# A change to a kernel

A Trainium2 kernel in raw Bass. Each change is traced through the code before it is run; then its result is given, and at the end why.

## The inputs

The reference program's inputs, by name, type and shape:

~~~text
x: float32 [32, 128, 128]
ctx_1024: float32 [32, 128, 128]
L0_attn_w_in: float32 [384, 128]
L0_attn_b_in: float32 [384]
L0_attn_w_out: float32 [128, 128]
L0_attn_b_out: float32 [128]
L0_xattn_wq: float32 [1024, 128]
L0_xattn_wk: float32 [1024, 128]
L0_xattn_wv: float32 [1024, 128]
L0_xattn_wo: float32 [128, 1024]
L0_ffn_up: float32 [8, 256, 128]
L0_ffn_gate: float32 [8, 256, 128]
L0_ffn_down: float32 [8, 128, 256]
L0_ffn_router: float32 [8, 128]
L0_ffn_w_up_s: float32 [256, 128]
L0_ffn_w_gate_s: float32 [256, 128]
L0_ffn_w_down_s: float32 [128, 256]
~~~

## The kernel

This version passes the check below. Parts that the changes do not touch are left out, as marked.

~~~python
from contextlib import ExitStack
import concourse.bass as bass
from concourse import mybir
F32 = mybir.dt.float32
BF16 = mybir.dt.bfloat16
U32 = mybir.dt.uint32
ALU = mybir.AluOpType
ACT = mybir.ActivationFunctionType
AX = mybir.AxisListType
NB = 32
NH = 16
NE = 8
S_SELF = float(8.0 ** -0.5)
S_X = 0.125
CHUNKS = [19, 13]
DEPTH = 4
SINP = [0, 0, 0, 0]
LEAD = {"A": 1.3, "B1": -2.5, "B2": -1, "C": -1.2, "D": 0, "E": 0.15, "F": 0, "tile": 2.4, "rate": 0.5}
TILES = [n + 7 for n in CHUNKS]
NT = sum(TILES)
def on(*args, **kw):
    return args, kw
def op_activation(e, *x, **k):
    return e.activation(*x, **k)
def op_bn_aggr(e, *x, **k):
    return e.bn_aggr(*x, **k)
def op_bn_stats(e, *x, **k):
    return e.bn_stats(*x, **k)
def op_matmul(e, *x, **k):
    return e.matmul(*x, **k)
def op_max(e, *x, **k):
    return e.max(*x, **k)
def op_max_index(e, *x, **k):
    return e.max_index(*x, **k)
def op_memset(e, *x, **k):
    return e.memset(*x, **k)
def op_reciprocal(e, *x, **k):
    return e.reciprocal(*x, **k)
def op_scalar_tensor_tensor(e, *x, **k):
    return e.scalar_tensor_tensor(*x, **k)
def op_tensor_copy(e, *x, **k):
    return e.tensor_copy(*x, **k)
def op_tensor_reduce(e, *x, **k):
    return e.tensor_reduce(*x, **k)
def op_tensor_scalar(e, *x, **k):
    return e.tensor_scalar(*x, **k)
def op_tensor_tensor(e, *x, **k):
    return e.tensor_tensor(*x, **k)
def op_transpose(e, *x, **k):
    return e.transpose(*x, **k)
def op_load_expert(e, at, index_g, index_d):
    at.append(e.value_load(index_g, min_val=0, max_val=7 * 512))
    at.append(e.value_load(index_d, min_val=0, max_val=7 * 256))
def op_matmul_expert(e, out, lhsT, table, at):
    return e.matmul(out, lhsT, table[:, bass.ds(at[0], 512)], start=True, stop=True)
def op_matmul_expert2(e, out, lhs, table, at):
    e.matmul(out, lhs[:, 0, :], table[:, bass.ds(at[1], 128)], start=True, stop=False)
    return e.matmul(out, lhs[:, 1, :], table[:, bass.ds(at[1] + 128, 128)], start=False, stop=True)
def op_dma_start(e, *x):
    return e.dma_start(*x)
def op_scatter(e, out, index, in_):
    return e.indirect_dma_start(out=out, out_offset=bass.IndirectOffsetOnAxis(ap=index, axis=0), in_=in_,
                                in_offset=None)
def op_gather(e, out, in_, index):
    return e.indirect_dma_start(out=out, out_offset=None, in_=in_,
                                in_offset=bass.IndirectOffsetOnAxis(ap=index, axis=0))
def size(ap):
    n = 1
    for k in ap.shape[1:]:
        n *= k
    return n
def pe_ns(fn, x, k):
# ... lines 73 to 80 left out
    if fn is op_transpose:
        return n * (0.84 if w.dtype == F32 else 0.42)
    ns = n / 2.4 * (4 if w.dtype == F32 else 1)
    return ns * {32: 0.35, 64: 0.63}.get(out.shape[0], 1)
def dve_ns(fn, x, k):
    n = max(size(a) for a in (*x[0:2], k.get("out"), k.get("in0")) if hasattr(a, "shape"))
    return (105 if fn is op_reciprocal else 65) + 1.05 * n
def act_ns(fn, x, k):
    return 53 + 0.83 * size(x[0]) + (93 if "accum_out" in k else 0) + (93 if "bias" in k else 0)
def pool_ns(fn, x, k):
    return 210 + (1.98 if size(x[0]) < 512 or x[-1] is ALU.add else 1.55) * size(x[0])
DMA_NS = 2400
def when(toks):
    t = 0
    for k in toks:
        if isinstance(k, Ring):
            s = k.next()
            t = max(t, when(s.free) if s else 1e9)
        elif isinstance(k, (list, set)) or (isinstance(k, tuple) and (not k or isinstance(k[0], tuple))):
            t = max(t, when(k))
        elif k:
            t = max(t, k[2])
    return t
class Queue:
    def __init__(self, sem, cost, lag):
        self.sem, self.n, self.ops, self.seen, self.cost, self.lag, self.clock = sem, 0, [], {}, cost, lag, 0
    def wait(self, *toks):
        for t in toks:
            if t is None:
                continue
            if isinstance(t, list):
                self.wait(*t)
                continue
            sem, val, _ = t
            if self.seen.get(id(sem), 0) < val:
                self.seen[id(sem)] = val
                self.ops.append(lambda e, sem=sem, val=val: e.wait_ge(sem, val))
    def do(self, fn, what, *toks, sig=True):
        self.wait(*toks)
        self.clock = max(self.clock, when(toks)) + self.cost(fn, *what)
        if not sig:
            self.ops.append(lambda e: fn(e, *what[0], **what[1]))
            return None
        self.n += 1
        self.ops.append(lambda e: fn(e, *what[0], **what[1]).then_inc(self.sem, 1))
        return (self.sem, self.n, self.clock + self.lag)
    def dma(self, stream, out, in_, *toks):
        return self.dma_by(op_dma_start, stream, on(out, in_), *toks)
    def dma_by(self, fn, stream, what, *toks):
        self.wait(*toks)
        stream[1] += 16
        self.clock = max(self.clock, when(toks)) + (450 if fn is op_dma_start else 1000)
        self.ops.append(lambda e: fn(e, *what[0]).then_inc(stream[0], 16))
        return (stream[0], stream[1], self.clock + DMA_NS)
class Slot:
    def __init__(self, ap, i):
        self.ap, self.i, self.free, self.held = ap, i, [], False
    def release(self, *toks):
        self.free = list(toks)
        self.held = False
class Ring:
    def __init__(self, aps):
        self.slots, self.at = [Slot(a, i) for i, a in enumerate(aps)], 0
    def next(self):
        n = len(self.slots)
        for i in range(n):
            s = self.slots[(self.at + i) % n]
            if not s.held:
                return s
        return None
    def take(self):
        s = self.next()
        assert s, f"all buffers are held: {self.slots[0].ap}"
        self.at = (s.i + 1) % len(self.slots)
        s.held = True
        return s, s.free
class Banks(Ring):
    def next(self):
        return min((s for s in self.slots if not s.held), key=lambda s: when(s.free), default=None)
def build(nc, A):
    ctx = ExitStack()
    with ctx:
        def sb(name, shape, dt=F32):
            return ctx.enter_context(nc.sbuf_tensor(name, shape, dt))
        def sem(name):
            return ctx.enter_context(nc.semaphore(name))
        def stream(name):
            return [sem(name), 0]
        pe, dve, act, pool, sp = (Queue(sem(f"q_{n}"), cost, lag) for n, cost, lag in (
            ("pe", pe_ns, 200), ("dve", dve_ns, 140), ("act", act_ns, 180), ("pool", pool_ns, 90), ("sp", None, 0)))
        P = ctx.enter_context(nc.psum_tensor("P", [128, 8, 512], F32))
        bank = [P[:, k, :] for k in range(8)]
        ps = Banks(bank)
        ident = sb("ident", [128, 128])
        identb = sb("identb", [128, 128], BF16)
        cos = sb("cos", [128, 128])
        sin = sb("sin", [128, 128])
        mask = sb("mask", [128, 128], BF16)
        iota = sb("iota", [128, 8])
# ... lines 180 to 184 left out
        OH = sb("OH", [128, NB, NE], BF16)
# ... lines 186 to 193 left out
        woutT = sb("woutT", [128, 128])
        wqT = sb("wqT", [128, 8, 128])
        wkT = sb("wkT", [128, 8, 128])
        wvT = sb("wvT", [128, 8, 128])
        woT = sb("woT", [128, 8, 128])
# ... lines 199 to 203 left out
        def staged(parts):
            s, free = stage.take()
            st = stage_stream[(stage.at - 1) % 4]
            for dst, src in parts:
                t = sp.dma(st, dst(s.ap), src, *free)
            return s, t
        stage_stream = [stream(f"d_st{i}") for i in range(4)]
        d_c = stream("d_c")
        for dst, src in ((ident, A["ident"]), (cos, A["cos"]), (sin, A["sin"]), (iota, A["iota"]),
                         (bqk, A["bqk"]), (bv, A["bvb"]),
                         (bo, A["bob"]), (steps, A["steps"]), (tri[:, :, :].rearrange("p a b -> p (a b)"), A["tri"])):
            t_c = sp.dma(d_c, dst[:, :], src)
        t_z = pool.do(op_memset, on(zero[:, :], 0.0))
        t_on = pool.do(op_memset, on(ones[:, :], 1.0))
        d_zero = stream("d_zero")
        t_idb = dve.do(op_tensor_copy, on(identb[:, :], ident[:, :]), t_c)
        t_nh = pool.do(op_memset, on(nhalf[:, :], -0.5))
        maskf, free = stage.take()
        st = stage_stream[(stage.at - 1) % 4]
        t = sp.dma(st, maskf.ap[:, 0, :], A["mask"])
        t_mask = dve.do(op_tensor_copy, on(mask[:, :], maskf.ap[:, 0, :]), t)
        maskf.release(t_mask)
        upf, free = stage.take()
        st = stage_stream[(stage.at - 1) % 4]
        t = sp.dma(st, upf.ap[:, 0, :], A["upper"])
        t_up = dve.do(op_tensor_copy, on(upper[:, :], upf.ap[:, 0, :]), t)
        upf.release(t_up)
        flip = [0]
        def evac(out, in_, *toks):
            flip[0] ^= 1
            if flip[0]:
                return dve.do(op_tensor_copy, on(out, in_), *toks)
            return act.do(op_activation, on(out, in_, ACT.Copy), *toks)
        def turn(s, t, n, outs, rows=128):
            done = []
            for b0 in range(0, n, 4):
                k = min(4, n - b0)
                p, pf = ps.take()
                for j in range(k):
                    tt = pe.do(op_transpose, on(p.ap[:, j * 128:j * 128 + rows],
                                                          s.ap[0:rows, b0 + j, :], ident[0:rows, 0:rows]),
                               t, t_c, *pf, sig=(j == k - 1))
                    pf = []
                ts = []
                for n_, (o, i) in enumerate(outs(b0, k, p.ap)):
                    if n_:
                        flip[0] ^= 1
                    ts.append(evac(o, i, tt))
                p.release(*ts)
                done += ts
                last = tt
            s.release(last)
            return done
        def v3(ap, k):
            return ap[:, 0:k * 128].rearrange("p (a n) -> p a n", a=k)
        W = {}
        def setup_a():
            s, t = staged([(lambda a: a[:, 0:3, :], A["L0_attn_w_in"].rearrange("(a p) d -> p a d", p=128)),
                           (lambda a: a[:, 3, :], A["L0_attn_w_out"])])
            W["a"] = turn(s, t, 4, lambda b0, k, p: [
                (winT[:, 0:256].rearrange("p (j d h) -> p j h d", j=2, d=8),
                 p[:, 0:256].rearrange("p (j h d) -> p j h d", j=2, d=8)),
                (winT[:, 256:384], p[:, 256:384]), (woutT[:, :], p[:, 384:512])])
            yield [ps]
            for name, dst in (("L0_xattn_wk", wkT), ("L0_xattn_wq", wqT)):
                src = A[name].rearrange("(t h f e) d -> h e f t d", t=8, h=2, e=2)
                s, t = staged([(lambda a, q=2 * h + e: a[32 * q:32 * q + 32, :, :], src[h, e])
                               for h in range(2) for e in range(2)])
                W[name] = turn(s, t, 8, lambda b0, k, p, dst=dst: [(dst[:, b0:b0 + 4, :], v3(p, 4))])
                yield [ps]
            s, t = staged([(lambda a: a[:, :, :], A["L0_xattn_wv"].rearrange("(t p) d -> p t d", p=128))])
            W["wv"] = turn(s, t, 8, lambda b0, k, p: [(wvT[:, b0:b0 + 4, :], v3(p, 4))])
            yield [ps]
            s, t = staged([(lambda a: a[:, :, :], A["L0_xattn_wo"].rearrange("o (t p) -> o t p", p=128))])
            W["wo"] = turn(s, t, 8, lambda b0, k, p: [(woT[:, b0:b0 + 4, :], v3(p, 4))])
            yield [ps]
        def setup_f():
# ... lines 281 to 283 left out
            W["f"] = []
            for half in range(2):
                for q, name in ((0, "L0_ffn_gate"), (1, "L0_ffn_up")):
                    src = A[name][4 * half:4 * half + 4].rearrange("e (t p) c -> p (e t) c", p=128)
                    s, t = staged([(lambda a: a[:, :, :], src)])
                    W["f"] += turn(s, t, 8, lambda b0, k, p, q=q, half=half: [
                        (wgu[:, 4 * half + b0 // 2:4 * half + b0 // 2 + 2, 256 * q:256 * q + 256],
                         p[:, :].rearrange("p (e n) -> p e n", e=2))])
                    yield [ps]
                src = A["L0_ffn_down"][4 * half:4 * half + 4].rearrange("e c (t h) -> c e t h", t=2)
                s, t = staged([(lambda a: a[:, :, :].rearrange("p (e t) h -> p e t h", t=2), src)])
                W["f"] += turn(s, t, 8, lambda b0, k, p, half=half: [
                    (wd[:, 4 * half + b0 // 2:4 * half + b0 // 2 + 2, :, :].rearrange("p e t n -> p (e t) n"), v3(p, 4))])
                yield [ps]
            s, t = staged([(lambda a: a[:, 0:2, :], A["L0_ffn_w_gate_s"].rearrange("(t p) c -> p t c", p=128)),
                           (lambda a: a[:, 2:4, :], A["L0_ffn_w_up_s"].rearrange("(t p) c -> p t c", p=128)),
                           (lambda a: a[:, 4:6, :], A["L0_ffn_w_down_s"].rearrange("c (t h) -> c t h", t=2))])
            def outs(b0, k, p):
                if b0 == 0:
                    return [(wgu[:, NE, :], p[:, :])]
                return [(wd[:, NE, :, :], v3(p, 2))]
            W["f"] += turn(s, t, 6, outs)
            yield ()
        xs = Ring([sb(f"x{i}", [128, 128]) for i in range(3)])
        d_x = [stream(f"d_x{i}") for i in range(3)]
        cs = Ring([sb(f"cx{i}", [128, 128]) for i in range(2)])
        d_cx = [stream(f"d_cx{i}") for i in range(2)]
        xab = Ring([sb(f"xab{i}", [128, 128]) for i in range(5)])
# ... lines 312 to 321 left out
        QS = Ring([sb(f"QS{i}", [75, NH, 128], BF16) for i in range(3)])
        KS = [sb(f"KS{i}", [75, NH, 128], BF16) for i in range(3)]
# ... lines 324 to 326 left out
        PS = Ring([sb(f"PS{i}", [128, 4, 128]) for i in range(4)])
# ... lines 328 to 335 left out
        t12 = Ring([sb(f"t12_{i}", [128, 4, 128]) for i in range(4)])
        rot = Ring([sb(f"rot{i}", [128, 2, 8, 128]) for i in range(2)])
        V = Ring([sb(f"V{i}", [128, NH, 64]) for i in range(2)])
        mxs = Ring([sb(f"mxs{i}", [128, 16]) for i in range(2)])
        mx = Ring([sb(f"mx{i}", [128, 16]) for i in range(8)])
        PX = Ring([sb(f"PX{i}", [128, 4, 128]) for i in range(3)])
        PT = Ring([sb(f"PT{i}", [128, 4, 128]) for i in range(3)])
# ... lines 343 to 375 left out
        def load(b, key, ring, st, name):
            s, free = ring.take()
            i = s.i
            loads[key, b] = (s, sp.dma(st[i], s.ap[:, :], A[name][b], *free))
        def norm(x_ap, out, *toks):
            s, free = st6.take()
            a = dve.do(op_bn_stats, on(s.ap[:, 0:6], x_ap), *toks, *free)
            a = dve.do(op_bn_aggr, on(s.ap[:, 6:8], s.ap[:, 0:6]), a)
            a = dve.do(op_tensor_scalar, on(s.ap[:, 8:9], s.ap[:, 7:8], 1e-5, None, ALU.add), a)
            a = pool.do(op_tensor_tensor, on(s.ap[:, 9:10], s.ap[:, 8:9], nhalf[:, :], ALU.pow), a, t_nh)
            yield a
            o, free = out
            a = dve.do(op_tensor_scalar, on(o, x_ap, s.ap[:, 6:7], s.ap[:, 9:10], ALU.subtract, ALU.mult),
                       a, *free)
            s.release(a)
            return a
        def transp(src, dst, toks, ring):
            p, pf = ring.take()
            a = pe.do(op_transpose, on(p.ap[:, 0:128], src, ident[:, :]), *toks, *pf)
            d, df = dst
            c = evac(d, p.ap[:, 0:128], a, *df)
            p.release(c)
            return a, c
        ST = {}
        passed = set()
        def stage_a(b):
# ... lines 402 to 447 left out
            K = KS[i]
            Z = A["z_qk"]
            ts = sp.dma(d_zs[b % 2], Z[b].rearrange("j m p t -> p j m t"), pt.ap[:, :, :, :], a)
            for g in range(3):
                for m in range(3):
                    sp.dma(d_sk[i], Q.ap[24 * g + 8 * m:24 * g + 8 * m + 8, :, :],
                           Z[b, 0, g].rearrange("(d h) t -> d h t", d=8), ts, *Qf)
                td = sp.dma(d_sk[i], K[24 * g:24 * g + 24, :, :],
                            Z[b, 1].rearrange("m (d h) t -> (m d) h t", d=8), ts, t_ks, *Qf)
            pt.release(ts)
            ST["A", b] = (xa, t2, vp, tv, Q, K, td)
        def stage_b1(b):
            xa, t2, vp, tv, Q, K, td = ST["A", b]
            yield [td, ps]
            m, mf = mxs.take()
            for g in range(4):
                p, pf = ps.take()
                for c in range(4):
                    h = 4 * g + c
                    t = pe.do(op_matmul, on(p.ap[:, c * 128:c * 128 + 128], Q.ap[0:72, h, :],
                                                           K[0:72, h, :], start=True, stop=True),
                              td, *pf, sig=(c == 3))
                    pf = []
                yield t
# ... lines 472 to 477 left out
            f = nmf[b % 2]
            a = dve.do(op_tensor_scalar, on(f[:, 0, :], m.ap[:, :], -1.0, None, ALU.mult), t, *nf)
            m.release(a)
            a = dve.do(op_tensor_copy, on(n.ap[:, 0, :], f[:, 0, :]), a)
            a = dve.do(op_tensor_tensor, on(f[:, 1, :], f[:, 0, :], n.ap[:, 0, :], ALU.subtract), a)
            a = dve.do(op_tensor_copy, on(n.ap[:, 1, :], f[:, 1, :]), a)
            a = dve.do(op_tensor_tensor, on(n.ap[:, 2, :], f[:, 1, :], n.ap[:, 1, :], ALU.subtract), a)
            yield [a, ps]
            p, pf = ps.take()
            pb = p.ap[0:48, 0:64].bitcast(BF16)
            a = pe.do(op_transpose, on(pb, n.ap[:, :, :].rearrange("p a h -> p (a h)"), identb[:, :]),
                      a, t_idb, *pf)
            c = act.do(op_activation, on(nmT[b % 2][:, :], pb, ACT.Copy), a, ST.get(("nmT", b % 2)))
            p.release(c)
            n.release(a)
            t = sp.dma(d_zn[b % 2], A["z_nm"][b], nmT[b % 2][:, :], c)
            tn = sp.dma(d_nm[b % 2], Q.ap[72:75, :, :], A["z_nm"][b].rearrange("(j h) t -> j h t", j=3), t)
            ST["nmT", b % 2] = t
            ST["B1", b] = tn
        def stage_b2(b):
            xa, t2, vp, tv, Q, K, td = ST["A", b]
            tn = ST["B1", b]
            yield [tn, ps]
            prev = []
            for g in range(4):
                p, pf = ps.take()
                for c in range(4):
                    h = 4 * g + c
                    t = pe.do(op_matmul, on(p.ap[:, c * 128:c * 128 + 128], K[0:75, h, :], Q.ap[0:75, h, :],
                                            start=True, stop=True), tn, *pf, sig=(c == 3))
                if g == 3:
                    Q.release(t)
                yield t
                s, sf = PS.take()
                te = act.do(op_activation, on(s.ap[:, :, :].rearrange("p h q -> p (h q)"), p.ap, ACT.Exp,
                                              scale=S_SELF), t, *sf)
                p.release(te)
                prev.append((s, te))
                yield [te, ps] if g == 3 else [ps]
            o, of = ps.take()
            for g in range(4):
                s, te = prev[g]
                for c in range(4):
                    h = 4 * g + c
                    tp = pe.do(op_matmul, on(o.ap[32 * c:32 * c + 32, g * 128:(g + 1) * 128], vp.ap[:, h, :],
                                             s.ap[:, c, :], start=True, stop=True), te, tv, *of, sig=(c == 3))
                s.release(tp)
            vp.release(tp)
            ot, otf = oT.take()
            c = act.do(op_activation, on(ot.ap[:, :], o.ap, ACT.Copy), tp, *otf)
            o.release(c)
            passed.add(("b2", b))
            yield [c, ps]
            p, pf = ps.take()
            for g in range(4):
                t = pe.do(op_transpose, on(p.ap[:, g * 128:g * 128 + 128], ot.ap[:, g * 128:g * 128 + 128],
                                                     ident[:, :]), c, *pf, sig=(g == 3))
                pf = []
            ot.release(t)
            pv = p.ap.rearrange("p (h d) -> p h d", h=NH)
            r, rf = rs.take()
            a = dve.do(op_reciprocal, on(r.ap[:, :].rearrange("p (h a) -> p h a", a=1), pv[:, :, 8:9]), t, *rf)
            n, nf = cn.take()
            a = dve.do(op_tensor_tensor, on(n.ap[:, :].rearrange("p (h d) -> p h d", h=NH), pv[:, :, 0:8],
                                                 r.ap[:, :].rearrange("p (h a) -> p h a", a=1).to_broadcast([128, NH, 8]),
                                                 ALU.mult), a, *nf)
            p.release(a)
            r.release(a)
            yield [a, ps]
            nt, ntf = cnT.take()
            tp, c = transp(n.ap[:, :], (nt.ap[:, :], ntf), [a], ps)
            n.release(tp)
            yield [c, ps]
            p, pf = ps.take()
            t = pe.do(op_matmul, on(p.ap[:, 0:128], nt.ap[:, :], woutT[:, :], start=True, stop=True), c, *pf)
            nt.release(t)
            x, xf = x1.take()
            a = dve.do(op_tensor_tensor, on(x.ap[:, :], p.ap[:, 0:128], xa.ap[:, :], ALU.add), t, t2, *xf)
            p.release(a)
            xa.release(a)
            yield a
            l, lf = lnr.take()
            tl = yield from norm(x.ap[:, :], (l.ap[:, :], lf), a)
            yield [tl, ps]
            ct, cf = cT.take()
            tp, c = transp(l.ap[:, :], (ct.ap[:, :], cf), [tl], ps)
            l.release(tp)
            ST["B", b] = (x, a, ct, c)
        def stage_c(b):
            if b + 1 < NB:
                load(b + 1, "c", cs, d_cx, "ctx_1024")
            cx, tcx = loads["c", b]
            yield [tcx, ps]
            xt, xf = cxT.take()
            tp, tk = transp(cx.ap[:, :], (xt.ap[:, :], xf), [tcx, t_c], ps)
            cx.release(tp)
            yield [tk, ps]
            R, Rf = rot.take()
            x, a, ct, tq = ST["B", b]
            tr = []
            for j, src, ts, w, name in ((1, xt, tk, wkT, "L0_xattn_wk"), (0, ct, tq, wqT, "L0_xattn_wq")):
                for half in range(2):
                    p, pf = ps.take()
                    for c in range(4):
                        t = pe.do(op_matmul, on(p.ap[:, c * 128:c * 128 + 128], w[:, 4 * half + c, :],
                                                src.ap[:, :], start=True, stop=True),
                                  ts, W[name], *pf, sig=(c == 3))
                        pf = []
                    if j == 0 and half == 1:
                        ct.release(t)
                    yield [t, t12]
                    T, Tf = t12.take()
                    r = R.ap[:, j, 4 * half:4 * half + 4, :]
                    a1 = dve.do(op_tensor_tensor, on(
                        r, p.ap.rearrange("p (c t) -> p c t", c=4),
                        cos[:, :].rearrange("p (a t) -> p a t", a=1).to_broadcast([128, 4, 128]), ALU.mult), t, *Rf)
                    yield a1
                    for q in range(4):
                        u = q ^ 1
                        t = act.do(op_activation, on(T.ap[32 * q:32 * q + 32, :, :].rearrange("p c t -> p (c t)"),
                                                     p.ap[32 * u:32 * u + 32, :], ACT.Copy), t, a1, *Tf, sig=(q == 3))
                    p.release(t)
                    yield t
                    t = (pool if SINP[2 * j + half] else dve).do(op_tensor_tensor, on(
                        T.ap[:, :, :], T.ap[:, :, :],
                        sin[:, :].rearrange("p (a t) -> p a t", a=1).to_broadcast([128, 4, 128]), ALU.mult), t)
                    yield t
                    t = pool.do(op_tensor_tensor, on(r, r, T.ap[:, :, :], ALU.add), t)
                    T.release(t)
                    tr.append(t)
                    yield [ps]
            v, vf = V.take()
            tv = []
            for half in range(2):
                p, pf = ps.take()
                t = pe.do(op_matmul, on(p.ap, xt.ap[:, :],
                                             wvT[:, 4 * half:4 * half + 4, :].rearrange("p a n -> p (a n)"),
                                             start=True, stop=True), W["wv"], *pf)
                yield t
                c = act.do(op_activation, on(v.ap[:, 8 * half:8 * half + 8, :].rearrange("p h d -> p (h d)"),
                                                  p.ap, ACT.Copy), t, *vf)
                p.release(c)
                tv.append(c)
                yield [ps]
            xt.release(t)
            ST["C", b] = (R, tr, v, tv)
        def stage_d(b):
            R, tr, v, tv = ST["C", b]
            x, tx1, _, _ = ST["B", b]
            yield [tr, ps]
            m, mf = mx.take()
            nb, nbf = mx.take()
            sm, smf = mx.take()
            ri, rif = mx.take()
            hist = {}
            outs = []
            for g in range(7):
                if g < 4:
                    p, pf = ps.take()
                    pe.do(op_matmul, on(p.ap.rearrange("p (c k) -> p c k", c=4), identb[:, :],
                                        mask[:, :].rearrange("p (a k) -> p a k", a=1).to_broadcast([128, 4, 128]),
                                        start=True, stop=False,
                                        skip_group_check=True), t_idb, t_mask, *pf, sig=False)
                    for c in range(4):
                        q = 4 * (g // 2) + c
                        lo = 64 * (g % 2)
                        t = pe.do(op_matmul, on(p.ap[:, c * 128:c * 128 + 128], R.ap[lo:lo + 64, 0, q, :],
                                                R.ap[lo:lo + 64, 1, q, :], start=False, stop=(c == 3),
                                                skip_group_check=True), tr, sig=(c == 3))
                    if g == 3:
                        R.release(t)
                yield [t, ps, oX] if g in (4, 6) else t
                if g < 4:
                    t = dve.do(op_tensor_reduce, on(m.ap[:, 4 * g:4 * g + 4],
                                                    p.ap.rearrange("p (h k) -> p h k", h=4), AX.X, ALU.max), t, *mf)
                    t = dve.do(op_tensor_scalar, on(nb.ap[:, 4 * g:4 * g + 4], m.ap[:, 4 * g:4 * g + 4], -S_X, None,
                                                    ALU.mult), t, *nbf)
                if 3 <= g and (g - 3) % 2:
                    k = g - 3
                    o, of = ps.take()
                    for c in range(4):
                        for u in range(2):
                            pt, to = hist[k - 1 + u]
                            h = 4 * (k - 1) + 2 * c + u
                            tp = pe.do(op_matmul, on(o.ap[64 * u:64 * u + 64, c * 128:c * 128 + 128], v.ap[:, h, :],
                                                     pt.ap[:, c, :], start=True, stop=True), to, tv, *of,
                                       sig=(c == 3 and u == 1))
                    hist[k][0].release(tp)
                    hist[k - 1][0].release(tp)
                    ox, oxf = oX.take()
                    to = evac(ox.ap[:, :, :].rearrange("p h q -> p (h q)"), o.ap, tp, *oxf)
                    o.release(to)
                    outs.append((ox, to))
                yield [t, hist[g - 2][1], ps, PT] if 2 <= g < 6 else t
                if g < 4:
                    e_, ef = PX.take()
                    for c in range(4):
                        h = 4 * g + c
                        te = act.do(op_activation, on(e_.ap[:, c, :], p.ap[:, c * 128:c * 128 + 128], ACT.Exp,
                                                      bias=nb.ap[:, h:h + 1], scale=S_X, accum_out=sm.ap[:, h:h + 1]),
                                    t, *ef, *smf)
                    p.release(te)
                    hist[g] = [e_, te]
                if 1 <= g < 5:
                    k = g - 1
                    e_, t1 = hist[k]
                    t1 = dve.do(op_reciprocal, on(ri.ap[:, 4 * k:4 * k + 4], sm.ap[:, 4 * k:4 * k + 4]), t1, *rif)
                    t1 = pool.do(op_tensor_tensor, on(
                        e_.ap[:, :, :], e_.ap[:, :, :],
                        ri.ap[:, 4 * k:4 * k + 4].rearrange("p (h a) -> p h a", a=1).to_broadcast([128, 4, 128]),
                        ALU.mult), t1)
                    hist[k] = [e_, t1]
                if 2 <= g < 6:
                    n, tn = hist[g - 2]
                    pp, pf = ps.take()
                    for c in range(4):
                        tn = pe.do(op_transpose, on(pp.ap[:, c * 128:c * 128 + 128], n.ap[:, c, :], ident[:, :]),
                                   tn, *pf, sig=(c == 3))
                    n.release(tn)
                    pt, ptf = PT.take()
                    tt = evac(pt.ap[:, :, :].rearrange("p h q -> p (h q)"), pp.ap, tn, *ptf)
                    pp.release(tt)
                    hist[g - 2] = [pt, tt]
                if g == 4:
                    passed.add(("d", b))
# ... lines 703 to 722 left out
        def stage_e(b):
# ... lines 724 to 734 left out
            ST["E", b] = (y, a, et, c)
        def gated(p, T, Tf, H, Hf, t):
            t = act.do(op_activation, on(T.ap[:, 0, :], p.ap[:, 0:256], ACT.Tanh, scale=0.5), t, *Tf)
            t = dve.do(op_scalar_tensor_tensor, on(out=T.ap[:, 1, :], in0=T.ap[:, 0, :], scalar=1.0,
                                                   in1=p.ap[:, 0:256], op0=ALU.add, op1=ALU.mult), t)
            t = dve.do(op_scalar_tensor_tensor, on(out=H.ap[:, :, :].rearrange("p a n -> p (a n)"), in0=T.ap[:, 1, :],
                                                   scalar=0.5, in1=p.ap[:, 256:512], op0=ALU.mult, op1=ALU.mult),
                       t, *Hf)
            p.release(t)
            T.release(t)
            return t
        def stage_f(b):
# ... lines 747 to 751 left out
            U = lgu[b % 2]
# ... lines 753 to 780 left out
        def dispatch(k):
# ... lines 782 to 829 left out
            for b in range(b0, b0 + n + 2):
# ... lines 831 to 833 left out
                if b >= b0 + 2:
                    c, r, tr = rows.pop(0)
                    yield [tr, d]
                    t = pool.dma_by(op_scatter, d_sc[r.i], on(A["z_xs"][k], pos[:, c:c + 1], r.ap[:, :]), tr, d, t_zero)
                    r.release(t)
                    ts.append(t)
                    yield [ers]
            ST["xs", k] = ts[-3:]
            ST["pos", k] = d
        def tile(k, j):
            r0 = 128 * (j - sum(TILES[:k]))
            yield [xst]
# ... lines 846 to 849 left out
            at = []
            pe.do(op_load_expert, on(at, exg[0:1, j:j + 1], exd[0:1, j:j + 1]), ST["ex", k], sig=False)
            xt, xtf = xsT.take()
            tp, t = transp(x.ap[:, :], (xt.ap[:, :], xtf), [t], ps)
            x.release(tp)
            yield [t, ps, hb, th]
            p, pf = ps.take()
            t = pe.do(op_matmul_expert, on(p.ap, xt.ap[:, :], wguf, at), t, *pf)
            xt.release(t)
            T, Tf = th.take()
            H, Hf = hb.take()
            t = gated(p, T, Tf, H, Hf, t)
            yield [t, ps, hT]
            p, pf = ps.take()
            for c in range(2):
                t = pe.do(op_transpose, on(p.ap[:, c * 128:c * 128 + 128], H.ap[:, c, :], ident[:, :]), t, *pf,
                          sig=(c == 1))
            H.release(t)
            G, Gf = hT.take()
            t = evac(G.ap[:, :, :].rearrange("p a n -> p (a n)"), p.ap[:, 0:256], t, *Gf)
            p.release(t)
            yield [t, ps, yst]
# ... lines 872 to 875 left out
            i = y.i
            t = evac(y.ap[:, :], p.ap[:, 0:128], t, *yf)
            p.release(t)
            t = sp.dma(d_yst[i], A["z_ys"][k][r0:r0 + 128, :], y.ap[:, :], t)
            y.release(t)
            ST.setdefault(("ys", k), []).append(t)
        def collect(k):
            b0, n = sum(CHUNKS[:k]), CHUNKS[k]
            got = []
            for b in range(b0, b0 + n + 2):
                if b < b0 + n:
                    yield [yg, ST["ys", k][-3:]]
                    y, yf = yg.take()
                    got.append((b, y, pool.dma_by(op_gather, d_yg[y.i], on(y.ap[:, :], A["z_ys"][k], pos[:, b:b + 1]),
                                                  ST["pos", k], ST["ys", k][-3:], *yf)))
                if b >= b0 + 2:
                    c, y, t = got.pop(0)
                    yield t
                    o, of = xo.take()
                    a = dve.do(op_tensor_tensor, on(o.ap[:, :], y.ap[:, :], xsum[:, c, :], ALU.add), t, ST["F", c],
                               *of)
                    y.release(a)
                    o.release(sp.dma(d_o[o.i], A["out"][c], o.ap[:, :], a))
        def run(g):
            for _ in g:
                pass
        load(0, "x", xs, d_x, "x")
        run(setup_a())
        load(0, "c", cs, d_cx, "ctx_1024")
        for k, n in enumerate(TILES):
            t_zero = sp.dma(d_zero, A["z_xs"][k].rearrange("(j p) d -> p j d", p=128),
                            zero[:, :].rearrange("p (a d) -> p a d", a=1).to_broadcast([128, n, 128]), t_z)
        jobs = {("setup", 0): (0, setup_f, (), [])}
        for b in range(NB):
            jobs["A", b] = (b + LEAD["A"], stage_a, (b,), [("a", b - 1), ("b2", b - 3)])
            jobs["B1", b] = (b + LEAD["B1"], stage_b1, (b,), [("A", b), ("B1", b - 1)])
            jobs["B2", b] = (b + LEAD["B2"], stage_b2, (b,), [("B1", b), ("b2", b - 1), ("C", b - 3), ("D", b - 4)])
            jobs["C", b] = (b + LEAD["C"], stage_c, (b,), [("B2", b), ("C", b - 1), ("D", b - 2)])
            jobs["D", b] = (b + LEAD["D"], stage_d, (b,), [("C", b), ("d", b - 1), ("setup", 0)])
            jobs["E", b] = (b + LEAD["E"], stage_e, (b,), [("D", b), ("E", b - 1), ("F", b - 2)])
            jobs["F", b] = (b + LEAD["F"], stage_f, (b,), [("E", b), ("F", b - 1)])
        for k, n in enumerate(CHUNKS):
            b0, t0, T = sum(CHUNKS[:k]), sum(TILES[:k]), TILES[k]
            jobs["dispatch", k] = (b0 + n, dispatch, (k,), [("F", b0 + n - 1), ("collect", k - 1)])
            for j in range(T):
                jobs["tile", t0 + j] = (b0 + n + LEAD["tile"] + LEAD["rate"] * j, tile, (k, t0 + j),
                                        [("dispatch", k), ("tile", t0 + j - DEPTH)])
            jobs["collect", k] = (b0 + n + 12, collect, (k,), [("tile", t0 + T - 1 - u) for u in range(DEPTH)])
        todo, live = list(jobs), []
        while todo or live:
            for j in list(todo):
                prio, f, args, before = jobs[j]
                if all(q[1] < 0 or q in passed for q in before):
                    live.append([(), prio, j, f(*args)])
                    todo.remove(j)
            live.sort(key=lambda v: (max(when([v[0]]) - pe.clock, 0), v[1], v[2]))
            v = live[0]
            assert when([v[0]]) < 1e9, [u[2] for u in live]
            try:
                v[0] = next(v[3])
            except StopIteration:
                live.pop(0)
                passed.add(v[2])
        for st in d_o:
            sp.wait((st[0], st[1], 0))
        block = ctx.enter_context(nc.Block())
        for name, q in (("sync", sp), ("tensor", pe), ("vector", dve), ("scalar", act), ("gpsimd", pool)):
            def body(eng, q=q):
                for op in q.ops:
                    op(eng)
            {"sync": block.sync, "tensor": block.tensor, "vector": block.vector, "scalar": block.scalar,
             "gpsimd": block.gpsimd}[name](body)
_INS = ['x', 'ctx_1024', 'L0_attn_w_in', 'L0_attn_b_in', 'L0_attn_w_out', 'L0_attn_b_out', 'L0_xattn_wq',
        'L0_xattn_wk', 'L0_xattn_wv', 'L0_xattn_wo', 'L0_ffn_up', 'L0_ffn_gate', 'L0_ffn_down', 'L0_ffn_router',
        'L0_ffn_w_up_s', 'L0_ffn_w_gate_s', 'L0_ffn_w_down_s']
def kernel(**inputs):
# ... lines 952 to 955 left out
    freqs = (f(1.0) / f(10000.0) ** (np.arange(0, 64, 2, dtype=f) / f(64))).astype(f)
    ang = np.arange(128, dtype=f)[:, None] * freqs[None, :]
    c, s = np.cos(ang).astype(f).T, np.sin(ang).astype(f).T
    i, j = np.arange(128)[:, None], np.arange(128)[None, :]
    band = np.where((j <= i) & (j >= i - 32), f(0), f(-1e30)).astype(f)
    arrays = {n: np.ascontiguousarray(inputs[n]) for n in _INS}
    arrays["ident"] = np.eye(128, dtype=f)
    arrays["cos"] = np.concatenate([c] * 4)
    arrays["sin"] = np.concatenate([-s, s, -s, s])
    arrays["mask"] = band
    arrays["iota"] = np.tile(np.arange(8, dtype=f), (128, 1))
    arrays["steps"] = np.tile(np.arange(32, dtype=f) * f(128), (128, 1))
    arrays["tri"] = np.tile(np.tril(np.ones((8, 8), f), -1).reshape(1, 64), (128, 1))
# ... lines 969 to 974 left out
    A = {n: nc.dram_tensor(f"in_{n}", a.shape, mybir.dt.from_np(a.dtype), kind="ExternalInput").ap()
         for n, a in arrays.items()}
    A["out"] = nc.dram_tensor("out_0", (32, 128, 128), F32, kind="ExternalOutput").ap()
    A["z_qk"] = nc.dram_tensor("z_qk", (32, 2, 3, 128, 128), BF16, kind="Internal").ap()
    A["z_nm"] = nc.dram_tensor("z_nm", (32, 48, 128), BF16, kind="Internal").ap()
    A["z_e"] = nc.dram_tensor("z_e", (32, 128, 128), F32, kind="Internal").ap()
    A["z_xs"] = [nc.dram_tensor(f"z_xs{i}", (n * 128, 128), F32, kind="Internal").ap() for i, n in enumerate(TILES)]
    A["z_ys"] = [nc.dram_tensor(f"z_ys{i}", (n * 128, 128), F32, kind="Internal").ap() for i, n in enumerate(TILES)]
# ... lines 983 to 986 left out
~~~

## The check

Each version is built for the chip and then run in the instruction-level simulator with its race detector on. The run must end, and the outputs must be finite and agree with the reference within bounds. A version can fail by a data race, a semaphore race, a deadlock, NaN or inf, wrong values, a read of memory that it has not written, or a refusal by the build. The simulator fills memory that was never written with NaN and refuses most reads of bytes that still belong to an earlier tile.

## Change 1, to the kernel above

~~~diff
--- before.py
+++ after.py
@@ -12,10 +12,10 @@
 NE = 8
 S_SELF = float(8.0 ** -0.5)
 S_X = 0.125
-CHUNKS = [19, 13]
-DEPTH = 4
-SINP = [0, 0, 0, 0]
-LEAD = {"A": 1.3, "B1": -2.5, "B2": -1, "C": -1.2, "D": 0, "E": 0.15, "F": 0, "tile": 2.4, "rate": 0.5}
+CHUNKS = [20, 12]
+DEPTH = 6
+SINP = [0, 1, 0, 0]
+LEAD = {"A": -0.7, "B1": -2.5, "B2": 0.75, "C": 0.4, "R": [-1.35, -0.2, -1.2, -1.2], "D": -2.6, "E": -2.25, "F": 1.15, "tile": 2.4, "rate": 0.425}
 TILES = [n + 7 for n in CHUNKS]
 NT = sum(TILES)
 def on(*args, **kw):
@@ -572,40 +572,7 @@
             tp, tk = transp(cx.ap[:, :], (xt.ap[:, :], xf), [tcx, t_c], ps)
             cx.release(tp)
             yield [tk, ps]
-            R, Rf = rot.take()
-            x, a, ct, tq = ST["B", b]
-            tr = []
-            for j, src, ts, w, name in ((1, xt, tk, wkT, "L0_xattn_wk"), (0, ct, tq, wqT, "L0_xattn_wq")):
-                for half in range(2):
-                    p, pf = ps.take()
-                    for c in range(4):
-                        t = pe.do(op_matmul, on(p.ap[:, c * 128:c * 128 + 128], w[:, 4 * half + c, :],
-                                                src.ap[:, :], start=True, stop=True),
-                                  ts, W[name], *pf, sig=(c == 3))
-                        pf = []
-                    if j == 0 and half == 1:
-                        ct.release(t)
-                    yield [t, t12]
-                    T, Tf = t12.take()
-                    r = R.ap[:, j, 4 * half:4 * half + 4, :]
-                    a1 = dve.do(op_tensor_tensor, on(
-                        r, p.ap.rearrange("p (c t) -> p c t", c=4),
-                        cos[:, :].rearrange("p (a t) -> p a t", a=1).to_broadcast([128, 4, 128]), ALU.mult), t, *Rf)
-                    yield a1
-                    for q in range(4):
-                        u = q ^ 1
-                        t = act.do(op_activation, on(T.ap[32 * q:32 * q + 32, :, :].rearrange("p c t -> p (c t)"),
-                                                     p.ap[32 * u:32 * u + 32, :], ACT.Copy), t, a1, *Tf, sig=(q == 3))
-                    p.release(t)
-                    yield t
-                    t = (pool if SINP[2 * j + half] else dve).do(op_tensor_tensor, on(
-                        T.ap[:, :, :], T.ap[:, :, :],
-                        sin[:, :].rearrange("p (a t) -> p a t", a=1).to_broadcast([128, 4, 128]), ALU.mult), t)
-                    yield t
-                    t = pool.do(op_tensor_tensor, on(r, r, T.ap[:, :, :], ALU.add), t)
-                    T.release(t)
-                    tr.append(t)
-                    yield [ps]
+            ST["cx", b] = (xt, tk)
             v, vf = V.take()
             tv = []
             for half in range(2):
@@ -619,10 +586,50 @@
                 p.release(c)
                 tv.append(c)
                 yield [ps]
-            xt.release(t)
-            ST["C", b] = (R, tr, v, tv)
+            ST["C", b] = (v, tv, t)
+        def stage_r(i):
+            b, j, half = i // 4, 1 - i % 4 // 2, i % 2
+            if j:
+                src, ts = ST["cx", b]
+                w, name = wkT, "L0_xattn_wk"
+            else:
+                _, _, src, ts = ST["B", b]
+                w, name = wqT, "L0_xattn_wq"
+            yield [ts, ps, rot] if i % 4 == 0 else [ts, ps]
+            if i % 4 == 0:
+                ST["rot", b] = (*rot.take(), [])
+            R, Rf, tr = ST["rot", b]
+            p, pf = ps.take()
+            for c in range(4):
+                t = pe.do(op_matmul, on(p.ap[:, c * 128:c * 128 + 128], w[:, 4 * half + c, :],
+                                        src.ap[:, :], start=True, stop=True),
+                          ts, W[name], *pf, sig=(c == 3))
+            if half == 1:
+                src.release(t, ST["C", b][2] if j else None)
+            passed.add(("r", i))
+            yield t
+            r = R.ap[:, j, 4 * half:4 * half + 4, :]
+            a1 = dve.do(op_tensor_tensor, on(
+                r, p.ap.rearrange("p (c t) -> p c t", c=4),
+                cos[:, :].rearrange("p (a t) -> p a t", a=1).to_broadcast([128, 4, 128]), ALU.mult), t, *Rf)
+            yield [a1, t12]
+            T, Tf = t12.take()
+            for q in range(4):
+                u = q ^ 1
+                t = act.do(op_activation, on(T.ap[32 * q:32 * q + 32, :, :].rearrange("p c t -> p (c t)"),
+                                             p.ap[32 * u:32 * u + 32, :], ACT.Copy), t, a1, *Tf, sig=(q == 3))
+            p.release(t)
+            yield t
+            t = (pool if SINP[i % 4] else dve).do(op_tensor_tensor, on(
+                T.ap[:, :, :], T.ap[:, :, :],
+                sin[:, :].rearrange("p (a t) -> p a t", a=1).to_broadcast([128, 4, 128]), ALU.mult), t)
+            yield t
+            t = pool.do(op_tensor_tensor, on(r, r, T.ap[:, :, :], ALU.add), t)
+            T.release(t)
+            tr.append(t)
         def stage_d(b):
-            R, tr, v, tv = ST["C", b]
+            v, tv, _ = ST["C", b]
+            R, _, tr = ST["rot", b]
             x, tx1, _, _ = ST["B", b]
             yield [tr, ps]
             m, mf = mx.take()
@@ -909,9 +916,13 @@
         for b in range(NB):
             jobs["A", b] = (b + LEAD["A"], stage_a, (b,), [("a", b - 1), ("b2", b - 3)])
             jobs["B1", b] = (b + LEAD["B1"], stage_b1, (b,), [("A", b), ("B1", b - 1)])
-            jobs["B2", b] = (b + LEAD["B2"], stage_b2, (b,), [("B1", b), ("b2", b - 1), ("C", b - 3), ("D", b - 4)])
-            jobs["C", b] = (b + LEAD["C"], stage_c, (b,), [("B2", b), ("C", b - 1), ("D", b - 2)])
-            jobs["D", b] = (b + LEAD["D"], stage_d, (b,), [("C", b), ("d", b - 1), ("setup", 0)])
+            jobs["B2", b] = (b + LEAD["B2"], stage_b2, (b,), [("B1", b), ("b2", b - 1), ("R", 4 * b - 9), ("D", b - 4)])
+            jobs["C", b] = (b + LEAD["C"], stage_c, (b,), [("C", b - 1), ("r", 4 * b - 7), ("D", b - 2)])
+            for i in range(4):
+                jobs["R", 4 * b + i] = (b + LEAD["R"][i], stage_r, (4 * b + i,),
+                                        [("B2" if i > 1 else "C", b), ("r", 4 * b + i - 1), ("d", b - 2)])
+            jobs["D", b] = (b + LEAD["D"], stage_d, (b,), [("C", b), *(("R", 4 * b + i) for i in range(4)), ("d", b - 1),
+                                                           ("setup", 0)])
             jobs["E", b] = (b + LEAD["E"], stage_e, (b,), [("D", b), ("E", b - 1), ("F", b - 2)])
             jobs["F", b] = (b + LEAD["F"], stage_f, (b,), [("E", b), ("F", b - 1)])
         for k, n in enumerate(CHUNKS):
~~~

### Trace

1. The diff in order.
 - Constants: `CHUNKS` becomes [20, 12], `DEPTH` 6, `SINP` [0, 1, 0, 0], and `LEAD` gets new numbers and a list "R". `TILES` becomes [27, 19].
 - `stage_c`: the K/Q projection and rotation block is removed. `ST["cx", b] = (xt, tk)` is added. `xt`, `V` and the PSUM banks remain in use.
 - End of `stage_c`: `xt.release(t)` goes and `ST["C", b] = (v, tv, t)` appears.
 - New `stage_r(i)`: one quarter of the rotation. It touches a bank, `rot`, `t12`, `xt` or `ct`, `wkT` or `wqT`, `cos` and `sin`.
 - `stage_d` takes `R` and `tr` from `ST["rot", b]`.
 - Jobs: B2, C and D get new predecessors and there are four R jobs per block.

2. Constants. 20+12 = 32 = `NB`, and 27+19 = 46 equals the former 26+20, so `NT` does not change. `z_xs` and `z_ys` are shaped from `TILES`. `jobs["tile", t0+j-DEPTH]` and `collect` both use `DEPTH`, so all last six tiles precede `collect`. `ST["ys", k][-3:]` covers every store if the `yst` ring has at most three slots; that ring's declaration and parts of `tile` are left out, so no finding is drawn.

3. Indices in `stage_r`. i=0: b=0, j=1, half=0. i=1: j=1, half=1. i=2: j=0, half=0. i=3: j=0, half=1. i=66: b=16, j=0, half=0. i=127: b=31, j=0, half=1. K comes first, then Q, as before. `SINP[i % 4]` differs from the old index 2*j+half, where K used entries 2 and 3; this only selects an engine, so values are the same.

4. Who holds names before reading? R 4b and 4b+1 need ("C", b), which writes `ST["cx", b]` and `ST["C", b]`. R 4b+2 and 4b+3 need ("B2", b), which writes `ST["B", b]`. `ST["rot", b]` is set at i%4==0, and ("r", i-1) orders the quarters' first steps. D needs all four R jobs, so `tr` has four tokens. Closed.

5. Does `rot` get reused early? It has two slots. R 4b needs ("d", b-2), and D(b-2) releases R at g==3, before it adds "d". Every quarter passes `*Rf` to the DVE write. The release token is the last PE score matmul, and the Trainium skill (TensorE page) says matmuls complete in program order. Closed.

6. `src.release(t, None)` for j=0: `Queue.wait` skips None and `when` skips falsy entries. For j=1, the second token is the last V matmul of C. C(b) waits for ("r", 4b-7), i.e. i=4(b-2)+1, the release of xt for b-2: at b=2 that is r 1, at b=1 it is negative. So at most two `cxT` are held. The ring's size is in left-out lines. For `ct`, B2(b) waits for R 4b-9 = 4(b-3)+3, the same point C(b-3) used to give.

7. Pool on the sine product (i%4==1). Pool waits for ACT's last copy; ACT waited for `a1`; DVE had waited for `t_c` at `t_idb`. So T, r and `sin` are all ordered before Pool. The in-place add then waits on Pool's own token, as different Pool instructions need. `T.release(t)` carries the Pool token to the next ACT writer. Both tensors are SBUF, legal for Pool. Closed.

8. Can the recorded waits form a cycle? Every token comes from an operation recorded earlier, so each wait points backward in one global order. Only the build-time asserts on held buffers remain; `yield [a1, t12]` guards `t12`, and `rot` is guarded by its yield. No cycle.

9. The removed block's waits. It contained `pe.do(op_matmul, ... src.ap ..., ts, W[name], *pf)` with `ts = tk` for j=1. `tk` is the token of `evac` that writes `xt` by DVE or ACT. The old V matmuls came after these on the PE queue, so `tk` was already met. What do the V matmuls wait for by themselves?

10. The line is `pe.do(op_matmul, on(p.ap, xt.ap[:, :], wvT...), W["wv"], *pf)`. `W["wv"]` is from `setup_a`, long before `tk`. `pf` is the history of the bank. `tk` is in neither by name. The K matmuls that wait for `tk` now stand in R 4b and R 4b+1, which need ("C", b), so they are recorded after both V matmuls.

11. Does `yield [tk, ps]` order it? It is a yield to the Python scheduler, which compares an estimate with `pe.clock`; it emits no `wait_ge`. No semaphore wait comes from it.

12. Does the bank give the wait by luck? `transp` releases its bank with `c` = tk, so taking that same bank would cover it. `Banks.next` picks the unheld bank with the smallest `when(free)`, and the just-released bank has about the newest time. With eight banks it is normally another one.

13. Does another job's PE wait cover it? That needs PE to wait for a later count of the same engine (DVE or ACT) between the transpose and the V matmul. A job waiting on a later operation of that engine has a later estimated time, so `live.sort` puts C first while either is pending. Coverage is possible in some blocks when delays are both zero and priorities favour another, but it must occur in all of 32 blocks. For b=0, C(0) has only negative predecessors and is live at once, with few competitors such as A(0) and `setup_f`.

14. What the chip does: the PE transpose is followed by a copy on DVE or ACT into `xt`, while the V matmul on PE reads `xt` as stationary operand. The Trainium skill (big picture page) says engines run independently and synchronize only through semaphores. So the write of `xt` and its read are unordered. In reverse, the next write of the slot waits for the release tokens, so only read-after-write is open.

15. Consequences could also be a refused read of an unwritten `xt` in an early block, or stale values later, depending on timing. The direct description is two unordered accesses to one SBUF tile, which the race detector checks.

16. Forecast by weight: the missing `tk` wait before the V matmuls is the first fault met, very probably already in an early block. Only accidental coverage in every block would save it. An assert over held rings (`cxT`, `PX`) under the new leads is possible but rests on left-out sizes and the schedule. A data race on `xt` is expected.

Verdict before the run: it fails with a data race (chance of passing: 10 in 100).

### Result

The version failed with a data race.

~~~text
RaceCondition: Single-core race (core 0)
READ(cxT0) without proper synchronization with prior op WRITE(cxT0) which is DVE instruction #31, but this READ is only synchronized with DVE instructions through #28.
Prior Instruction I-9397 : DVE TensorCopy wait:S[q_pe]>=25 out=[dt.float32@cxT0_set:[[128, 128], [1, 128]]] in=[dt.float32@P_set+1024:[[4096, 128], [1, 128]]]  update:S[q_dve]++1
Current Instruction I-1355 :  PE Matmult out=[dt.float32@P_set+2048:[[4096, 128], [1, 512]]] in=[dt.float32@wvT_set:[[1024, 128], [1, 512]], dt.float32@cxT0_set:[[128, 128], [1, 128]]] start_tensor_calc=True stop_tensor_calc=True tile_size=(128, 128) tile_position=(0, 0)  update:S[q_pe]++1
~~~

## Trying a fix

Steps 9 and 10 found it. The Matmult I-1355 reading `wvT` and `cxT0` is the first V product; DVE TensorCopy #31, I-9397, is the `evac` behind `tk`, while PE is synchronized only through #28. The V matmul itself must wait for `tk`.

~~~diff
--- before.py
+++ after.py
@@ -580,5 +580,5 @@
                 t = pe.do(op_matmul, on(p.ap, xt.ap[:, :],
                                              wvT[:, 4 * half:4 * half + 4, :].rearrange("p a n -> p (a n)"),
-                                             start=True, stop=True), W["wv"], *pf)
+                                             start=True, stop=True), tk, W["wv"], *pf)
                 yield t
                 c = act.do(op_activation, on(v.ap[:, 8 * half:8 * half + 8, :].rearrange("p h d -> p (h d)"),
~~~

Both V matmuls of every block now follow the copy into `xt`, whichever engine `evac` picked; the release tokens already guard the next write. The wait points to an earlier operation, so it adds no cycle. It can move `pe.clock` and thus the recorded order, which may meet a held-buffer assert, although the failing version did build. A second race hidden behind this one, in left-out lines or under `DEPTH` 6, is the larger risk. A pass is likely. Chance of passing: 85 in 100.

The patched version passed the check.

The pass confirms that the wait on `tk` closes the reported race, and that neither a second race nor a held-buffer assert follows under the new leads; the patched version was not run on a chip. The patch cures the fault. It gives up only an overlap that was never safe, and keeps the `R` jobs and new constants. In the printed code, the K matmuls in `stage_r` already name the token through `ts`.

## Why change 1 failed

Engines are ordered only through semaphores, by the Trainium skill's big picture page, and only `Queue.wait` records a `wait_ge`. In the older kernel the K projections, with `ts` equal to `tk`, stood ahead of the V matmuls on the in-order PE queue, so PE had already waited.

A chip has the same hazard, since PE may load `xt` before the copy lands. No run shown here produced wrong values from it.

The trace in hindsight. Steps 9 to 11 decided it, and step 12 rightly expected the bank to give no cover.

In step 6, "the same point C(b-3) used to give" holds for the release of `ct`, but not for the ends of the jobs: the old C job ended after its V copies, whereas `R` 4b-9 ends after the Q rotation's Pool add. The index 4(b-3)+3 is right, and the verdict does not depend on it.

Step 13's coverage was a guess; the result shows none at this read. Its condition is too narrow: a wait on an operation of another engine that had itself waited for the copy would cover the read too. The ring doubts in steps 2 and 6, and the one about `cxT` in step 16, rested on left-out lines. Step 16 is false in one detail: it counts `PX` among the left-out sizes: its declaration is printed with three slots, so only the schedule was open there. The patched version keeps the new jobs and leads and meets no assert.

To carry over. When a block that waits on a token is moved behind another reader of the same tile, check that the remaining reader is still ordered after that token, by naming it in its own `do` call or by an earlier wait on the same queue that implies it. A `yield` on the token is only a scheduling hint here.
